# Four graph layers of neighbour attention over 1024 nodes

A Trainium2 kernel in Tile, and a series of changes to it. Each change is traced through the code, then its result is given.

`sparse_path` orders the nodes by degree in `graph`, keeps up to 24 neighbours of each in `lists`, and `slots` turns them into gather indices `idx` and masks `marks`. `project` multiplies node features by the layer weights on the tensor engine and stores rows in DRAM tables, from which each unit of 128 nodes gathers its neighbours. Generators such as `at_once`, `slots`, `loaded` and the tails are interleaved by `next` calls and by `others`, so the code order of instructions follows the yields. Tile adds the waits and hands each tag its `bufs` slots in the order of first writes; most PSUM results of `sparse_path` share the four-slot tag `ps`. `dense_path` is a second formulation with full masks.

## The inputs

The reference program's inputs, by name, type and shape:

~~~text
x: float32 [16, 1024, 128]
adj: int32 [1024, 1024]
L0_gnn_Wq: float32 [128, 128]
L0_gnn_Wk: float32 [128, 128]
L0_gnn_Wv: float32 [128, 128]
L0_gnn_Wo: float32 [128, 128]
L0_gnn_bo: float32 [128]
L0_gnn_ln1_g: float32 [128]
L0_gnn_ln1_b: float32 [128]
L0_gnn_W1: float32 [128, 256]
L0_gnn_b1: float32 [256]
L0_gnn_W2: float32 [256, 128]
L0_gnn_b2: float32 [128]
L0_gnn_ln2_g: float32 [128]
L0_gnn_ln2_b: float32 [128]
L1_gnn_W: float32 [128, 128]
L1_gnn_a_src: float32 [128]
L1_gnn_a_dst: float32 [128]
L1_gnn_ln_gamma: float32 [128]
L1_gnn_ln_beta: float32 [128]
L2_gnn_Wq: float32 [128, 128]
L2_gnn_Wk: float32 [128, 128]
L2_gnn_Wv: float32 [128, 128]
L2_gnn_Wo: float32 [128, 128]
L2_gnn_bo: float32 [128]
L2_gnn_ln1_g: float32 [128]
L2_gnn_ln1_b: float32 [128]
L2_gnn_W1: float32 [128, 256]
L2_gnn_b1: float32 [256]
L2_gnn_W2: float32 [256, 128]
L2_gnn_b2: float32 [128]
L2_gnn_ln2_g: float32 [128]
L2_gnn_ln2_b: float32 [128]
L3_gnn_Wq: float32 [128, 128]
L3_gnn_Wk: float32 [128, 128]
L3_gnn_Wv: float32 [128, 128]
L3_gnn_Wo: float32 [128, 128]
L3_gnn_bo: float32 [128]
L3_gnn_ln1_g: float32 [128]
L3_gnn_ln1_b: float32 [128]
L3_gnn_W1: float32 [128, 256]
L3_gnn_b1: float32 [256]
L3_gnn_W2: float32 [256, 128]
L3_gnn_b2: float32 [128]
L3_gnn_ln2_g: float32 [128]
L3_gnn_ln2_b: float32 [128]
~~~

## The kernel

This version passes the check below. Parts that the changes do not touch are left out, as marked.

~~~python
from contextlib import ExitStack
import numpy as np
import concourse.bacc as bacc
import concourse.bass as bass
import concourse.tile as tile
from concourse import mybir
from concourse._compat import with_exitstack
from concourse.bass_utils import run_bass_kernel_spmd
from concourse.masks import make_identity
F32 = mybir.dt.float32
BF16 = mybir.dt.bfloat16
I32 = mybir.dt.int32
AF = mybir.ActivationFunctionType
ALU = mybir.AluOpType
PSUM = bass.MemoryType.PSUM
DRAM = bass.MemoryType.DRAM
P = 128
D = 128
H = 8
HD = 16
FF = 256
F = FF // P
EPS = 1e-5
SLOPE = 0.2
NEG = -(2.0**100)
FLOOR = -(2.0**99)
TINY = 1e-30
ATTN = ("Wq", "Wk", "Wv", "Wo", "bo", "ln1_g", "ln1_b", "W1", "b1", "W2", "b2", "ln2_g", "ln2_b")
GAT = ("W", "a_src", "a_dst", "ln_gamma", "ln_beta")
LAYERS = (("L0", ATTN), ("L1", GAT), ("L2", ATTN), ("L3", ATTN))
B = 16
N = 1024
T = N // P
GR = 2
G = B // GR
HF = 2
GH = G // HF
ROW = G * D
S = 4
J = P // 32
CAPS = (24, 16, 16) + 12 * (12,) + 15 * (8,) + 2 * (4,)
TOP = max(CAPS)
QUADS = TOP // S
ROUNDS = [[sum(CAPS[t * J + j] > S * r for j in range(J)) for r in range(QUADS)] for t in range(T)]
ROUNDS = [[n for n in ns if n] for ns in ROUNDS]
CHUNK = {}
# ... lines 47 to 50 left out
NC = len(CHUNK)
STEPS = 16
GRAPH_STEPS = 9
AHEAD = 3
LIMIT = 1e25
def rows_of(v, n=P):
    return bass.AP(tensor=v.tensor, offset=v.offset, ap=[[0, n], [1, v.shape[0]]])
@with_exitstack
def sparse_path(ctx: ExitStack, tc: tile.TileContext, a: dict, out: bass.AP, flag):
    nc = tc.nc
    const = ctx.enter_context(tc.tile_pool(name="const", bufs=1))
    dram = ctx.enter_context(tc.tile_pool(name="dram", bufs=1, space=DRAM))
    banks = ctx.enter_context(tc.tile_pool(name="banks", bufs=4, space=PSUM))
    ybanks = ctx.enter_context(tc.tile_pool(name="ybanks", bufs=2, space=PSUM))
    accs = ctx.enter_context(tc.tile_pool(name="accs", bufs=1, space=PSUM))
    def bank(shape):
        return banks.tile(shape, F32, tag="ps", name="ps")
    ident = const.tile([P, P], F32, name="ident")
    make_identity(nc, ident)
    centre = const.tile([P, P], F32, name="centre")
    nc.vector.tensor_scalar(centre, ident, 1.0 / D, None, ALU.subtract)
    rep = const.tile([P, J, S, 32], F32, name="rep")
    nc.gpsimd.memset(rep, 0.0)
    for j in range(J):
# ... lines 75 to 77 left out
        )
    def rep_of(j, whole=False):
        q = slice(0, P) if whole else slice(32 * j, 32 * j + 32)
        return rep[q, j].rearrange("p s n -> p (s n)")
    power = const.tile([P, GH], F32, name="power")
    nc.vector.memset(power, -0.5)
    root = const.tile([P, 1], F32, name="root")
    nc.vector.memset(root, (EPS / D) ** 0.5)
    idx = const.tile([P, 2, T, J, QUADS], I32, name="idx")
    marks = const.tile([P, NC, 32], F32, name="marks")
    places = const.tile([P, GR, HF, T], I32, name="places")
    bad = const.tile([P, T], F32, name="bad")
    seen = const.tile([P, 2, G * H], F32, name="seen")
    nc.gpsimd.memset(seen, 0.0)
    wts = ctx.enter_context(tc.tile_pool(name="wts", bufs=2))
    states = ctx.enter_context(tc.tile_pool(name="states", bufs=2))
    inputs = ctx.enter_context(tc.tile_pool(name="inputs", bufs=4))
    gathers = ctx.enter_context(tc.tile_pool(name="gathers", bufs=AHEAD + 1))
    reps = ctx.enter_context(tc.tile_pool(name="reps", bufs=2))
    ones_ = ctx.enter_context(tc.tile_pool(name="ones_", bufs=1))
    twos = ctx.enter_context(tc.tile_pool(name="twos", bufs=2))
    exps = ctx.enter_context(tc.tile_pool(name="exps", bufs=2))
    scratch = ctx.enter_context(ExitStack())
    s1 = scratch.enter_context(tc.tile_pool(name="s1", bufs=1))
    s3 = scratch.enter_context(tc.tile_pool(name="s3", bufs=3))
    def gather_buffer():
        return gathers.tile([P, max(4 * ROW, J * (ROW + G))], F32, tag="e", name="e")
    little = twos.tile([P, GH * D], F32, tag="y", name="little")
    at = [0]
    def some(*shape, dtype=F32):
        n = at[0]
        at[0] += int(np.prod(shape))
        t = little[:, n : at[0]]
        t = t if dtype == F32 else t.bitcast(dtype)
        return t.rearrange("p (j k) -> p j k", k=shape[-1])
    lists, mark32 = some(T, TOP), some(1, 32)
    val, used = some(J, QUADS), some(J, QUADS)
    val_i, part = some(J, QUADS, dtype=I32), some(J, QUADS, dtype=I32)
    def fetch_edges(fetch):
        edges = s3.tile([P, N], I32, tag="edges", name="edges")
        fetch(edges)
        return edges
    def graph(wide):
        def by_columns(t):
            return fetch_edges(
                lambda e: nc.sync.dma_start(e, a["adj"][t * P : (t + 1) * P, :])
            )
        ahead = [by_columns(t) for t in range(3)]
        yield 0
        iota, values, vs = wide[0][:, :N], wide[0][:, N : 2 * N], wide[0][:, 2 * N : 4 * N]
        junk = wide[1][:, :N]
        sel = wide[1][:T, N : 2 * N].rearrange("k (t n) -> k t n", n=P)
        whole = wide[1][:, 2 * N : 3 * N].bitcast(I32)
        nc.gpsimd.iota(whole, pattern=[[1, N]], base=0, channel_multiplier=0)
        cols_i = s1.tile([P, 2, T], I32, name="cols_i")
        nc.gpsimd.iota(cols_i[:, 0, :], pattern=[[0, T]], base=0, channel_multiplier=1)
        nc.gpsimd.iota(cols_i[:, 1, :], pattern=[[1, T]], base=0, channel_multiplier=0)
        nc.gpsimd.memset(lists, 0.0)
        caps = s1.tile([P, T], F32, name="caps")
        cols = s1.tile([P, 2, T], F32, name="cols")
        nid = s1.tile([P, T], F32, name="nid")
        three = s1.tile([P, T, 3], BF16, name="three")
        deg = s1.tile([P, T], F32, name="deg")
        for t in range(T):
# ... lines 142 to 146 left out
            if t == 2:
                nc.sync.dma_start(caps, a["caps"])
                nc.vector.tensor_copy(cols, cols_i)
                nc.vector.tensor_copy(iota, whole)
# ... lines 151 to 157 left out
                nc.vector.tensor_reduce(
                    mark32.rearrange("p o i -> p (o i)"),
                    ident.rearrange("p (s i) -> p i s", i=32),
                    mybir.AxisListType.X, ALU.add,
# ... lines 162 to 164 left out
            yield 1
        nc.vector.tensor_scalar(three[:, :, 2], deg, 255.0, None, ALU.min)
        def over_partitions(col):
            ps = bank([T, P])
            nc.tensor.transpose(ps, col, ident)
            turn = s1.tile([T, P], F32, tag="turn", name="turn")
            nc.vector.tensor_copy(turn, ps)
            dst = accs.tile([P, HF, GH * D], F32, tag="acc", name="acc")
            dst = dst.rearrange("p h d -> p (h d)")
            for t in range(T):
                nc.tensor.matmul(
                    dst[:, t * P : (t + 1) * P], sel[:, t, :], turn, start=True, stop=True
                )
            return dst
        key = s1.tile([P, T], F32, name="key")
        nc.vector.scalar_tensor_tensor(key, deg, float(N), nid, ALU.mult, ALU.subtract)
        keys = over_partitions(key)
        rank = s1.tile([P, T], F32, name="rank")
# ... lines 183 to 189 left out
        pack = s1.tile([P, T], F32, name="pack")
        nc.vector.tensor_scalar(pack, nid, -1.0, float(2 * N * N + N), ALU.mult, ALU.add)
        nc.vector.scalar_tensor_tensor(pack, rank, -2.0 * N, pack, ALU.mult, ALU.add)
        perm = s1.tile([P, T, N], BF16, name="perm")
# ... lines 194 to 211 left out
        node = s1.tile([P, T], F32, name="node")
        sorted_ = s1.tile([P, T, 3], F32, name="sorted")
# ... lines 214 to 217 left out
        node_i = s1.tile([P, T], I32, name="node_i")
        nc.vector.tensor_copy(node_i, node)
        ahead = []
        def by_position(q):
            return fetch_edges(lambda e: nc.gpsimd.indirect_dma_start(
                out=e, out_offset=None, in_=a["adj"][:, :],
                in_offset=bass.IndirectOffsetOnAxis(ap=node_i[:, q : q + 1], axis=0),
            ))
# ... lines 226 to 232 left out
        low = s1.tile([P, T], F32, name="low")
        nc.vector.tensor_tensor(bad, sorted_[:, :, 2], caps, ALU.is_gt)
        nc.vector.tensor_scalar(low, sorted_[:, :, 2], 1.0, None, ALU.is_lt)
        nc.vector.tensor_tensor(bad, bad, low, ALU.add)
        yield 1
        for q in range(T):
# ... lines 239 to 243 left out
            for k in range(0, top, 8):
                nc.vector.max(lists[:, q, k : k + 8], v)
                if k + 8 < top:
                    last, v = v, vs[:, N:] if k % 16 == 0 else vs[:, :N]
                    nc.vector.match_replace(v, lists[:, q, k : k + 8], last, 0.0)
                yield 1
            if q == 0:
                yield "placed"
    def slots():
        def spread(q):
            ps = bank([P, J, TOP])
            for j in range(J):
                nc.tensor.matmul(
                    ps[:, j, :], rep_of(j, True), lists[:, q, :], start=True, stop=True
                )
            return ps
        ps = spread(0)
        yield
        for q in range(T):
            for s in range(S):
                at = slice(32 * s, 32 * s + 32)
                nc.vector.tensor_copy(
                    val[at], ps[at].rearrange("p j (k s) -> p j k s", s=S)[:, :, :, s]
                )
            if 0 < q < T - 1:
                ps = spread(q + 1)
            def flat(v):
                return v.rearrange("p j k -> p (j k)")
            nc.vector.tensor_copy(flat(val_i), flat(val))
            for k, (by, op) in enumerate(
                ((2 * N - 1, ALU.bitwise_and), (11, ALU.logical_shift_right))
            ):
                nc.vector.tensor_scalar(flat(part), flat(val_i), by, None, op)
                nc.vector.tensor_scalar(
                    flat(idx[:, k, q]), flat(part), -1.0, float(N), ALU.mult, ALU.add
                )
            nc.vector.tensor_scalar(flat(used), flat(val), 0.0, None, ALU.is_gt)
            for r, n in enumerate(ROUNDS[q]):
                c = CHUNK[q, r, 0]
                nc.vector.tensor_tensor(
                    marks[:, c : c + n, :],
                    used[:, :n, r : r + 1].to_broadcast([P, n, 32]),
                    mark32.to_broadcast([P, n, 32]),
                    ALU.mult,
                )
            yield
            if q == 0:
                ps = spread(1)
                yield
    w = {}
    def centred(t, width):
        m = wts.tile([P, width // D], F32, tag=f"mean{width // D}", name="mean")
        rows = t.rearrange("p (f d) -> p f d", d=D)
        nc.vector.tensor_reduce(m, rows, mybir.AxisListType.X, ALU.add)
        nc.vector.tensor_scalar(m, m, 1.0 / D, None, ALU.mult)
        nc.vector.tensor_tensor(
            rows, rows, m.rearrange("p (f o) -> p f o", o=1).to_broadcast([P, width // D, D]),
            ALU.subtract,
        )
    def load_weights(layer):
        t = wts.tile([P, 2 * D], F32, tag="Wkv", name="Wkv")
        nc.sync.dma_start(t[:, :D], a[f"{layer}_gnn_Wk"])
        nc.sync.dma_start(t[:, D:], a[f"{layer}_gnn_Wv"])
        w[layer, "Wkv"] = t
        yield
        for name in ATTN:
            src = a[f"{layer}_gnn_{name}"]
            if name in ("Wq", "Wo", "W1"):
                t = wts.tile([P, src.shape[1]], F32, tag=name, name=name)
                nc.sync.dma_start(t, src)
            elif name == "W2":
                t = wts.tile([P, F, D], F32, tag=name, name=name)
                nc.sync.dma_start(t, src.rearrange("(f p) d -> p f d", p=P))
            elif name == "b1":
                t = wts.tile([P, F], F32, tag=name, name=name)
                with nc.allow_non_contiguous_dma(reason="a bias, once"):
                    nc.sync.dma_start(t, src.rearrange("(f p) -> p f", p=P))
            elif name == "bo":
                t = wts.tile([P, D], F32, tag=name, name=name)
                nc.sync.dma_start(t, rows_of(src))
            elif layer == LAYERS[-1][0] and name.startswith("ln2"):
                t = const.tile([P, D], F32, name=name)
                nc.sync.dma_start(t, rows_of(src))
            elif name.startswith("ln") or name == "b2":
                t = wts.tile([P, 1], F32, tag=name, name=name)
                nc.sync.dma_start(t, src.rearrange("(p o) -> p o", o=1))
            else:
                continue
            w[layer, name] = t
        yield
        centred(w[layer, "Wo"], D)
        centred(w[layer, "bo"], D)
        centred(w[layer, "W2"].rearrange("p f d -> p (f d)"), F * D)
        ps = bank([P, F])
        for f in range(F):
            nc.tensor.matmul(
                ps[:, f : f + 1], w[layer, "W1"][:, f * P : (f + 1) * P], w[layer, "b2"],
                start=True, stop=True,
            )
        nc.vector.tensor_tensor(w[layer, "b1"], w[layer, "b1"], ps, ALU.subtract)
        nc.vector.tensor_tensor(w[layer, "ln1_b"], w[layer, "ln1_b"], w[layer, "b2"], ALU.add)
    wg = const.tile([P, D + 2], F32, name="wg")
    def load_graph_weights():
        for name in GAT[3:]:
            t = const.tile([P, 1], F32, name=name)
            nc.sync.dma_start(t, a[f"L1_gnn_{name}"].rearrange("(p o) -> p o", o=1))
            w["L1", name] = t
        nc.sync.dma_start(wg[:, :D], a["L1_gnn_W"])
        ends = const.tile([P, 2], F32, name="ends")
        for k, name in enumerate(("a_dst", "a_src")):
            nc.sync.dma_start(
                ends[:, k : k + 1], a[f"L1_gnn_{name}"].rearrange("(p o) -> p o", o=1)
            )
        yield
        ps = bank([P, P])
        nc.tensor.transpose(ps, wg[:, :D], ident)
        wgT = wts.tile([P, P], F32, tag="Wo", name="wgT")
        nc.vector.tensor_copy(wgT, ps)
        ps = bank([P, 2])
        nc.tensor.matmul(ps, wgT, ends, start=True, stop=True)
        nc.vector.tensor_copy(wg[:, D:], ps)
        centred(wg[:, :D], D)
    tables = {}
    for l, (_, names) in enumerate(LAYERS):
        for g in range(GR):
            width = 2 * ROW if names is ATTN else ROW + G
            tables[l, g] = dram.tile([N, width], F32, name=f"table{l}{g}")
    kept = {
        (l, g): dram.tile([T, P, HF, GH * P], F32, name=f"kept{l}{g}")
# ... lines 373 to 376 left out
    def project(l, g, t, h, x, kv=None):
        if l:
            nc.sync.dma_start(kept[l, g][t, :, h, :], x.rearrange("p g n -> p (g n)"))
        table = tables[l, g][t * P : (t + 1) * P, :]
        if LAYERS[l][1] is ATTN:
            if kv is None:
                kv = twos.tile([P, 2, GH, D], F32, tag="kv", name="kv")
            for i in range(0, GH, 2):
                ps = bank([P, 2, 2 * D])
                for k in range(2):
                    nc.tensor.matmul(
                        ps[:, k, :], x[:, i + k, :], w[LAYERS[l][0], "Wkv"],
                        start=True, stop=True,
                    )
                nc.scalar.copy(
                    kv[:, :, i : i + 2, :].rearrange("p c g d -> p g c d"),
                    ps.rearrange("p g (c d) -> p g c d", d=D),
                )
                yield
            nc.sync.dma_start(
                table.rearrange("p (c x) -> p c x", c=2)[:, :, h * GH * D : (h + 1) * GH * D],
                kv.rearrange("p c g d -> p c (g d)"),
            )
            return
        kv = twos.tile([P, GH * D + GH], F32, tag="kv", name="kv")
        if h == 0:
            srcs[g, t] = const.tile([P, G], F32, name=f"src{g}{t}")
        for i in range(0, GH, 2):
            ps = bank([P, 2, D + 2])
            for k in range(2):
                nc.tensor.matmul(ps[:, k, :], x[:, i + k, :], wg, start=True, stop=True)
            nc.scalar.copy(
                kv[:, i * D : (i + 2) * D].rearrange("p (g d) -> p g d", d=D), ps[:, :, :D]
            )
            to = GH * D + i
            nc.scalar.copy(
                kv[:, to : to + 2].rearrange("p (g o) -> p g o", o=1), ps[:, :, D : D + 1]
            )
            at = h * GH + i
            nc.scalar.copy(
                srcs[g, t][:, at : at + 2].rearrange("p (g o) -> p g o", o=1), ps[:, :, D + 1 :]
            )
            yield
        nc.sync.dma_start(table[:, h * GH * D : (h + 1) * GH * D], kv[:, : GH * D])
        nc.sync.dma_start(table[:, ROW + h * GH : ROW + (h + 1) * GH], kv[:, GH * D :])
    def normed(y):
        z = twos.tile([P, GH, D], F32, tag="o", name="z")
        total = smalls.tile([P, GH], F32, tag="total", name="total")
        for i in range(GH):
            nc.scalar.activation(
                z[:, i, :], y[:, i, :], AF.Square, scale=D**-0.5, bias=root,
                accum_out=total[:, i : i + 1],
            )
        yield
        rstd = smalls.tile([P, GH], F32, tag="rstd", name="rstd")
        nc.gpsimd.tensor_tensor(rstd, total, power, ALU.pow)
        yield
        for i in range(GH):
            nc.scalar.activation(z[:, i, :], y[:, i, :], AF.Copy, scale=rstd[:, i : i + 1])
        return z
    def turned(z, dst, gain=None, shift=None):
        ps = bank([P, GH, P])
        for i in range(GH):
            nc.tensor.transpose(ps[:, i, :], z[:, i, :], ident)
        if gain is None:
            nc.scalar.copy(dst, ps)
        else:
            nc.scalar.activation(dst, ps, AF.Identity, bias=shift, scale=gain)
    def over_graphs(v):
        return v.rearrange("p (o d) -> p o d", o=1).to_broadcast([P, GH, D])
    def finish(l, g, t, h, z, gain, shift):
        if l + 1 < len(LAYERS):
            xn = states.tile([P, GH, P], F32, tag="xT", name="xT")
            turned(z, xn, gain, shift)
            yield
            yield from project(l + 1, g, t, h, xn)
            return
        o = twos.tile([P, GH, D], F32, tag="kv", name="outs")
        nc.gpsimd.tensor_tensor(o, z, over_graphs(gain), ALU.mult)
        nc.gpsimd.tensor_tensor(o, o, over_graphs(shift), ALU.add)
        nc.gpsimd.indirect_dma_start(
            out=out.rearrange("n (k c) -> (n k) c", k=GR * HF),
            out_offset=bass.IndirectOffsetOnAxis(ap=places[:, g, h, t : t + 1], axis=0),
            in_=o.rearrange("p g d -> p (g d)"), in_offset=None,
        )
    def attention_tail(l, g, t, h, o):
        layer = LAYERS[l][0]
        p = {n: w[layer, n] for n in ATTN if (layer, n) in w}
        xt = xs[l, g, t][:, h]
        for _ in range(h):
            yield
        oT = twos.tile([P, GH, P], F32, tag="oT", name="oT")
        turned(o, oT)
        yield
        ps = ybanks.tile([P, GH, D], F32, tag="yps", name="yps")
        for i in range(GH):
            nc.tensor.matmul(ps[:, i, :], oT[:, i, :], p["Wo"], start=True, stop=False)
            nc.tensor.matmul(ps[:, i, :], xt[:, i, :], centre, start=False, stop=True)
        yield
        y = twos.tile([P, GH, D], F32, tag="y", name="y")
        nc.vector.tensor_tensor(y, ps, over_graphs(p["bo"]), ALU.add)
        yield
        z = yield from normed(y)
        yield
        x1 = twos.tile([P, GH, P], F32, tag="oT", name="x1")
        turned(z, x1, p["ln1_g"], p["ln1_b"])
        yield
        f1 = ones_.tile([P, F, GH * P], F32, tag="f1", name="f1")
        for f in range(F):
            ps = bank([P, GH * P])
            nc.tensor.matmul(
                ps, p["W1"][:, f * P : (f + 1) * P], x1.rearrange("p g n -> p (g n)"),
                start=True, stop=True,
            )
            nc.scalar.activation(f1[:, f, :], ps, AF.Relu, bias=p["b1"][:, f : f + 1])
        yield
        ps = ybanks.tile([P, GH, D], F32, tag="yps", name="yps")
# ... lines 494 to 504 left out
    def graph_tail(l, g, t, h, o):
        for _ in range(h):
            yield
        ps = ybanks.tile([P, GH, D], F32, tag="yps", name="yps")
        for i in range(GH):
            nc.tensor.matmul(ps[:, i, :], xs[l, g, t][:, h, i, :], centre, start=True, stop=True)
        yield
        y = twos.tile([P, GH, D], F32, tag="y", name="y")
        nc.vector.tensor_tensor(y, o, ps, ALU.add)
        yield
        z = yield from normed(y)
        yield
        yield from finish(l, g, t, h, z, w["L1", "ln_gamma"], w["L1", "ln_beta"])
    def natural(g, t, h, rows, kv=None):
        xn = states.tile([P, GH, P], F32, tag="xT", name="xT")
        turned(rows, xn)
        yield
        yield from project(0, g, t, h, xn, kv)
    def columns(g, h, n=1):
        at = (g * HF + h) * GH * D
        return slice(at, at + n * GH * D)
    def at_leisure(g):
        def fetch(k):
            rows = ones_.tile([P, GH, D], F32, tag="xg", name="xg")
            if k < T * HF:
                nc.sync.dma_start(
                    rows.rearrange("p g d -> p (g d)"),
                    a["x"][k // HF * P : (k // HF + 1) * P, columns(g, k % HF)],
                )
            return rows
        rows = fetch(0)
        yield
        for k in range(T * HF):
            steps = natural(g, k // HF, k % HF, rows)
            next(steps)
            rows = fetch(k + 1)
            yield
            yield from steps
    def at_once(g):
        spare = reps.tile([P, J, ROW], F32, tag="qr", name="spare")
        def fetch(t):
            if t < T:
                nc.sync.dma_start(
                    spare[:, t % J, :], a["x"][t * P : (t + 1) * P, columns(g, 0, HF)]
                )
        for t in range(3):
            fetch(t)
        yield
        for t in range(T):
            fetch(t + 3)
            rows = spare[:, t % J, :].rearrange("p (h g d) -> p h g d", h=HF, g=GH)
            both = []
            for h in range(HF):
                kv = None
                if h:
                    kv = exponents()[:, : 2 * GH * D].rearrange("p (c g d) -> p c g d", c=2, g=GH)
                both.append(natural(g, t, h, rows[:, h], kv))
            while both:
                advance(both)
                yield
    def exponents():
        return exps.tile([P, max(map(sum, ROUNDS)) * G * H], F32, tag="ex", name="ex")
    units = [(l, g, t) for l in range(len(LAYERS)) for g in range(GR) for t in range(T)]
    parts = []
    for u, (l, g, t) in enumerate(units):
        many = 2 if LAYERS[l][1] is ATTN else J
        for r, n in enumerate(ROUNDS[t]):
            for j in range(0, n, many):
                parts.append((u, r, j, min(many, n - j)))
    es, prs, exs, qs, ofs, accums = {}, {}, {}, {}, {}, {}
    def is_attention(u):
        return LAYERS[units[u][0]][1] is ATTN
    def loaded(u):
        if u >= len(units):
            return
        l, g, t = units[u]
        xs[units[u]] = inputs.tile([P, HF, GH, P], F32, tag="x", name="x")
        if l == 0:
            for h in range(HF):
                if u:
                    rows = ones_.tile([P, GH, D], F32, tag="q", name="rows")
                else:
                    rows = twos.tile([P, GH, D], F32, tag="o", name="rows")
                nc.gpsimd.indirect_dma_start(
                    out=rows.rearrange("p g d -> p (g d)"), out_offset=None,
                    in_=a["x"].rearrange("n (k c) -> (n k) c", k=GR * HF),
                    in_offset=bass.IndirectOffsetOnAxis(ap=places[:, g, h, t : t + 1], axis=0),
                )
                yield
                turned(rows, xs[units[u]][:, h])
            yield
            return
        nc.sync.dma_start(
            xs[units[u]].rearrange("p h g n -> p (h g n)"),
            kept[l, g][t].rearrange("p h c -> p (h c)"),
        )
    def queries(u):
        l, g, t = units[u]
        if not is_attention(u):
            ps = bank([P, J, G])
            for j in range(J):
                nc.tensor.matmul(ps[:, j, :], rep_of(j, True), srcs[g, t], start=True, stop=True)
            ofs[u] = smalls.tile([P, J, G], F32, tag="of", name="of")
            nc.scalar.copy(ofs[u], ps)
            return
        qs[u] = reps.tile([P, J, ROW], F32, tag="qr", name="qr")
        for h in range(HF):
            q = ones_.tile([P, GH * D], F32, tag="q", name="q")
            ps = bank([P, GH, D])
            for i in range(GH):
                nc.tensor.matmul(
                    ps[:, i, :], xs[l, g, t][:, h, i, :], w[LAYERS[l][0], "Wq"],
                    start=True, stop=True,
                )
            nc.scalar.copy(q, ps.rearrange("p g d -> p (g d)"))
            yield
            pss = []
            for j in range(J):
                ps = bank([P, GH * D])
                nc.tensor.matmul(ps, rep_of(j), q[32 * j : 32 * j + 32], start=True, stop=True)
                pss.append(ps)
            for j in range(J):
                nc.scalar.copy(qs[u][:, j, h * GH * D : (h + 1) * GH * D], pss[j])
            yield
# ... lines 629 to 648 left out
    def products(i):
        u, r, j, n = parts[i]
        prs[i] = [prods.tile([P, 2, ROW], F32, tag="pr", name="pr")]
        nc.vector.tensor_tensor(
            prs[i][0][:, :n, :], es[i][:, :n, :ROW], qs[u][:, j : j + n, :], ALU.mult
        )
    def exponentials(i):
# ... lines 656 to 658 left out
        sc = smalls.tile([P, es[i].shape[1], G * heads], F32, tag="sc", name="sc")
# ... lines 660 to 679 left out
    def weighted(i, k0):
# ... lines 681 to 686 left out
        if not is_attention(u):
            prs.setdefault(i, []).append(prods.tile([P, 2, ROW], F32, tag="pr", name="pr"))
# ... lines 689 to 697 left out
    def last_round(t, j):
        return max(r for r, n in enumerate(ROUNDS[t]) if n > j)
    def summed(i):
# ... lines 701 to 704 left out
        if u not in accums:
            accums[u] = accs.tile([P, HF, GH * D], F32, tag="acc", name="acc")
# ... lines 707 to 718 left out
    def divided(u):
# ... lines 720 to 729 left out
        both = smalls.tile([P, 2, G * heads], F32, tag="both", name="both")
# ... lines 731 to 733 left out
        for h in range(HF):
            o = twos.tile([P, GH, D], F32, tag="o", name="o")
# ... lines 736 to 742 left out
            )
            tails.append((attention_tail if heads > 1 else graph_tail)(l, g, t, h, o))
        n = G * heads
        nc.gpsimd.tensor_tensor(seen[:, :, :n], seen[:, :, :n], both, ALU.add)
    tails = []
    fronts = []
    slow = []
    def advance(gens):
        for gen in list(gens):
            if next(gen, "end") == "end":
                gens.remove(gen)
    pace = [0.0, 0.0]
    def others():
        pace[0] += pace[1]
        while pace[0] >= 1.0:
            advance(tails)
            pace[0] -= 1.0
        for gens in (fronts or slow,):
            if gens and next(gens[0], "end") == "end":
                gens.pop(0)
    with tc.manual_schedule():
        wide = [gather_buffer() for _ in range(AHEAD + 1)]
        setup, entry, weights = graph(wide), at_once(0), load_weights("L0")
        next(setup)
        next(weights)
        next(entry)
        for e in wide[1::-1] + wide[2:]:
            nc.gpsimd.memset(e, 0.0)
        more = [weights, load_graph_weights()]
        rest = slots()
        for i, room in enumerate(setup):
            if i == T:
                for gen in more:
                    next(gen)
            if room == "placed":
                for gen in (loaded(0), queries(0)):
                    for _ in gen:
                        next(entry, None)
                next(rest)
                next(rest)
            elif room:
                next(entry, None)
        for _ in entry:
            pass
        scratch.close()
        prods = ctx.enter_context(tc.tile_pool(name="prods", bufs=4))
        smalls = ctx.enter_context(tc.tile_pool(name="smalls", bufs=3))
        slow.append(at_leisure(1))
        for i in range(AHEAD):
            gathered(i)
        fronts.extend([rest, loaded(1)] + more)
        closing = None
        begun = 0
        for i in range(len(parts) + 1):
            here = i < len(parts)
            u = parts[i][0] if here else len(units)
            if here:
                l = units[u][0]
# ... lines 801 to 852 left out
    fine = smalls.tile([P, 2, G * H], F32, tag="both", name="fine")
    nc.vector.tensor_scalar(fine, seen, LIMIT, None, ALU.is_lt)
    counts = const.tile([P, 3], F32, name="counts")
# ... lines 856 to 859 left out
    one = const.tile([P, 1], F32, name="one")
# ... lines 861 to 865 left out
def dense_path(ctx: ExitStack, tc: tile.TileContext, a: dict, out: bass.AP):
# ... lines 867 to 870 left out
    HS = 32
    G = 2
    J = H // G
    W = 512
    NW = N // W
    TW = W // P
    assert NW == 2
    const = ctx.enter_context(tc.tile_pool(name="const", bufs=1))
    two = ctx.enter_context(tc.tile_pool(name="two", bufs=2))
    nodes = ctx.enter_context(tc.tile_pool(name="nodes", bufs=4))
    one = ctx.enter_context(tc.tile_pool(name="one", bufs=1))
    probs = ctx.enter_context(tc.tile_pool(name="probs", bufs=4))
    small = ctx.enter_context(tc.tile_pool(name="small", bufs=4))
    big = ctx.enter_context(tc.tile_pool(name="big", bufs=3, space=PSUM))
    sm = ctx.enter_context(tc.tile_pool(name="sm", bufs=2, space=PSUM))
    def bank(shape, dtype=F32):
        return sm.tile(shape, dtype, tag="sm", name="ps")
    def rows(v, n=P):
        return bass.AP(tensor=v.tensor, offset=v.offset, ap=[[0, n], [1, v.shape[0]]])
    def over_nodes(t):
        return t.rearrange("p (o d) -> p o d", o=1).to_broadcast([P, T, D])
    ident = const.tile([P, P], F32, name="ident")
    make_identity(nc, ident)
    identb = const.tile([P, P], BF16, name="identb")
    nc.vector.tensor_copy(identb, ident)
    behind = const.tile([P, 1], F32, name="behind")
# ... lines 897 to 899 left out
    power = const.tile([P, T], F32, name="power")
    nc.vector.memset(power, -0.5)
    tops, vals = [], []
    for i in range(2):
        t = const.tile([P, T, G, P], F32, name=f"top{i}")
        nc.gpsimd.memset(t, 0.0)
        tops.append(t)
        v = const.tile([P, T, H, HS], F32, name=f"val{i}")
# ... lines 908 to 910 left out
    mask = const.tile([P, T, N], BF16, name="mask")
    maskT = const.tile([P, T, N], BF16, name="maskT")
    for t in range(T):
        edges = probs.tile([P, N], I32, tag="p", name="edges")
# ... lines 915 to 922 left out
    for layer, names in LAYERS:
        for name in names:
            src = a[f"{layer}_gnn_{name}"]
            tag = f"{layer}{name}"
            if name in ("Wq", "Wk"):
                t = const.tile([P, G, J, HS], F32, name=tag)
# ... lines 929 to 934 left out
            elif name in ("Wv", "Wo", "W", "W1"):
                t = const.tile([P, src.shape[1]], F32, name=tag)
                nc.sync.dma_start(t, src)
            elif name == "W2":
                t = const.tile([P, F, D], F32, name=tag)
                nc.sync.dma_start(t, src.rearrange("(f p) d -> p f d", p=P))
            elif name == "b1":
                t = const.tile([P, F], F32, name=tag)
                with nc.allow_non_contiguous_dma(reason="a bias, once"):
                    nc.sync.dma_start(t, src.rearrange("(f p) -> p f", p=P))
            elif name == "a_src":
                t = const.tile([P, 1], F32, name=tag)
                nc.sync.dma_start(t, src.rearrange("(p o) -> p o", o=1))
            elif name == "a_dst":
                c = const.tile([P, 1], F32, name=tag + "c")
                nc.sync.dma_start(c, src.rearrange("(p o) -> p o", o=1))
                t = const.tile([P, P], F32, name=tag)
                nc.vector.tensor_copy(t, c.to_broadcast([P, P]))
            else:
                t = const.tile([P, D], F32, name=tag)
                nc.sync.dma_start(t, rows(src))
            w[layer, name] = t
    def transposed(src, dst):
        for i in range(NW):
            ps = bank([P, TW, P])
            for k in range(TW):
                nc.tensor.transpose(ps[:, k, :], src[:, i * TW + k, :], ident)
            nc.scalar.copy(dst[:, i * W : (i + 1) * W], ps.rearrange("p k n -> p (k n)"))
    def layer_norm(y, gain, shift, dst):
        mv = small.tile([P, T, 2], F32, tag="mv", name="mv")
        for t in range(T):
            st = small.tile([P, 6], F32, tag="st", name="st")
            nc.vector.bn_stats(st, y[:, t, :])
            nc.vector.bn_aggr(mv[:, t, :], st)
        rstd = small.tile([P, T], F32, tag="rstd", name="rstd")
# ... lines 970 to 977 left out
    def attention(p, xr, i):
        top, val = tops[i % 2], vals[i % 2]
        xT = one.tile([P, N], F32, tag="xT", name="xT")
        transposed(xr, xT)
        xb = one.tile([P, T, D], F32, tag="xb", name="xb")
        nc.gpsimd.tensor_tensor(xb, xr, over_nodes(p["bo"]), ALU.add)
        q = two.tile([P, G, N], F32, tag="q", name="q")
        k = two.tile([P, G, N], F32, tag="k", name="k")
# ... lines 986 to 1009 left out
        for t in range(T):
            for g in range(G):
                so_far = small.tile([P, J], F32, tag="so_far", name="so_far")
                for c in range(NW):
                    cols = slice(c * W, (c + 1) * W)
                    s = [big.tile([P, 2, W], F32, tag="big", name="s") for _ in range(J // 2)]
# ... lines 1016 to 1039 left out
        o = one.tile([P, T, D], F32, tag="o", name="o")
        for g in range(G):
            for c in range(NW):
# ... lines 1043 to 1045 left out
                def scores(t):
                    s = [big.tile([P, 2, W], F32, tag="big", name="s") for _ in range(J // 2)]
# ... lines 1048 to 1057 left out
                    for half in range(J // 2):
                        e[t, half] = probs.tile([P, 2, W], F32, tag="p", name="e")
# ... lines 1060 to 1069 left out
                sums = two.tile([P, W], F32, tag="sums", name="sums")
# ... lines 1071 to 1076 left out
                rec = small.tile([P, TW, J, 1], F32, tag="rec", name="rec")
# ... lines 1078 to 1086 left out
        oT = one.tile([P, N], F32, tag="oT", name="oT")
        transposed(o, oT)
        y = one.tile([P, T, D], F32, tag="y", name="y")
# ... lines 1090 to 1099 left out
        x1 = one.tile([P, T, D], F32, tag="oT", name="x1")
        layer_norm(y, p["ln1_g"], p["ln1_b"], x1)
        x1T = one.tile([P, N], F32, tag="x1T", name="x1T")
        transposed(x1, x1T)
        nc.gpsimd.tensor_tensor(x1, x1, over_nodes(p["b2"]), ALU.add)
        f1 = one.tile([P, F, N], F32, tag="f1", name="f1")
# ... lines 1106 to 1113 left out
        y = one.tile([P, T, D], F32, tag="y", name="y")
# ... lines 1115 to 1126 left out
        xn = nodes.tile([P, T, D], F32, tag="x", name="x")
        layer_norm(y, p["ln2_g"], p["ln2_b"], xn)
        return xn
    def graph_attention(p, xr, i):
        xT = one.tile([P, N], F32, tag="xT", name="xT")
        transposed(xr, xT)
        h = one.tile([P, T, D], F32, tag="o", name="h")
        hT = one.tile([P, N], F32, tag="oT", name="hT")
        to = one.tile([P, N], F32, tag="x1T", name="to")
# ... lines 1136 to 1155 left out
        of = small.tile([P, T], F32, tag="of", name="of")
        nc.vector.tensor_copy(of, ps)
        y = one.tile([P, T, D], F32, tag="y", name="y")
        for t in range(T):
            s = probs.tile([P, N], F32, tag="p", name="s")
            nc.scalar.activation(s, to, AF.Identity, bias=of[:, t : t + 1])
            nc.vector.scalar_tensor_tensor(s, s, SLOPE, s, ALU.mult, ALU.max)
            m = small.tile([P, 1], F32, tag="m", name="m")
# ... lines 1164 to 1167 left out
            neg = small.tile([P, 1], F32, tag="neg", name="neg")
            nc.vector.tensor_scalar(neg, m, -1.0, None, ALU.mult)
            total = small.tile([P, 1], F32, tag="total", name="total")
            e = probs.tile([P, N], F32, tag="p", name="e")
            nc.scalar.activation(e, s, AF.Exp, bias=neg, accum_out=total)
            eT = two.tile([P, T, P], F32, tag="eT", name="eT")
# ... lines 1174 to 1182 left out
            rec = small.tile([P, 1], F32, tag="rec1", name="rec")
# ... lines 1184 to 1189 left out
        xn = nodes.tile([P, T, D], F32, tag="x", name="x")
        layer_norm(y, p["ln_gamma"], p["ln_beta"], xn)
        return xn
    with tc.For_i(0, B, 2) as b0:
        xr = []
        for b in range(2):
            t = nodes.tile([P, T, D], F32, tag="x", name="x")
# ... lines 1197 to 1210 left out
def kernel(**inputs):
    nc = bacc.Bacc("TRN2", target_bir_lowering=False, num_devices=1, dynamic_dma_scratch_size=8192)
    arrays, aps = {}, {}
    def given(name, v):
        v = np.ascontiguousarray(v)
        arrays[f"in_{name}"] = v
        aps[name] = nc.dram_tensor(
            f"in_{name}", v.shape, mybir.dt.from_np(v.dtype), kind="ExternalInput"
        ).ap()
# ... lines 1220 to 1224 left out
    out = nc.dram_tensor("out", [N, B * D], F32, kind="ExternalOutput").ap()
    with tile.TileContext(nc) as tc:
        with tc.tile_pool(name="last", bufs=1) as last:
            flag = last.tile([1, 1], I32, name="flag")
# ... lines 1229 to 1235 left out
~~~

## The check

Each version is built for the chip and then run in the instruction-level simulator with its race detector on. The run must end, and the outputs must be finite and agree with the reference within bounds. A version can fail by a data race (a PSUM bank conflict among them), a semaphore race, a deadlock, NaN or inf, wrong values, a read of memory that it has not written, or a refusal by the build. The simulator fills memory that was never written with NaN and refuses most reads of bytes that still belong to an earlier tile. Tile gives a tile its slot at its first write; tiles of one tag take their slots in the order in which the code first writes them, while other ready work may be reordered; a deadlock over slots is found when the kernel is built.

## Change 1, to the kernel above

~~~diff
--- before.py
+++ after.py
@@ -584,7 +584,7 @@
                 if u:
                     rows = ones_.tile([P, GH, D], F32, tag="q", name="rows")
                 else:
-                    rows = twos.tile([P, GH, D], F32, tag="o", name="rows")
+                    rows = states.tile([P, GH, D], F32, tag="xT", name="rows")
                 nc.gpsimd.indirect_dma_start(
                     out=rows.rearrange("p g d -> p (g d)"), out_offset=None,
                     in_=a["x"].rearrange("n (k c) -> (n k) c", k=GR * HF),
~~~

The change takes the first unit's `rows` in `loaded` from tag `xT` of `states` instead of tag `o` of `twos`. Two things are to be checked: whether the last read of each earlier `xT` tile can run before the write that needs its slot, with `entry` advanced in between, and whether `rows` keeps its gathered data until `turned` has read it.

`states` has two slots for tag `xT`. One trip of `at_once` takes four `next(entry)`: in the first both `natural` generators write an `xT` tile, in the second and third `project` reads it at `i` 0 and, for the last time, at `i` 2, and the fourth only stores. Before `yield "placed"` the printed yields advance `entry` eight times in the `t` loop, once before the `q` loop and three times at `q` 0, where `CAPS` reaches 24. By that count those are three whole trips, so `loaded(0)` starts between two.

The first `rows` takes a slot and `loaded` yields. `entry` writes a new pair of `xT` tiles, the second once `turned` has read `rows`. Both slots are now the pair's, and the second gather needs one. The pair's last reads write `ps` tiles in the trip's third step. Tag `ps` is first written in code order, and `turned` of the second `rows` stands before that step. It reads the data still waiting for a slot, so the circle closes.

The first `rows` keeps its slot until its transposes have read it; the second is never filled.

Verdict: it deadlocks.

Result: the version deadlocked.

~~~text
DeadlockException: Deadlock detected!
Tile rows_551 (needed by I-554, InstDMACopy from kernel.py::588) is waiting for a slot of tag 'xT' of pool 'states' (bufs=2); all of that tag's slots are held by xT_531, xT_538.
If the tiles on a line above must be live at the same time, raise bufs= for their tag or give some of them another tag.
  line 1226, in kernel: with tile.TileContext(nc) as tc:
~~~

## Change 2, to the kernel above

~~~diff
--- before.py
+++ after.py
@@ -287,9 +287,6 @@
                     ALU.mult,
                 )
             yield
-            if q == 0:
-                ps = spread(1)
-                yield
     w = {}
     def centred(t, width):
         m = wts.tile([P, width // D], F32, tag=f"mean{width // D}", name="mean")
~~~

The change removes from `slots` the separate `spread(1)` after the first position and the yield that followed it. Two things are to be checked: whether `ps` holds the spread of `lists[:, q, :]` for every `q` when `val` is copied from it, and whether the remaining yields of `rest` leave `idx` and `marks` written before the gathers and sums that read them.

`slots` fills `ps` with `spread(0)` before its loop. At `q` 0 the work on `val`, `idx` and `marks` starts from that tile, and the condition `if 0 < q < T - 1:` is false, so `ps` stays what it was. With `ps = spread(1)` gone, nothing rebinds the name before `q` 1. There `val[at]` is copied from `ps` again, which still holds `lists[:, 0, :]`, since a tile keeps its slot until its last read. Only then does `ps = spread(q + 1)` load position 2, and from `q` 2 to 7 list and position agree.

So `idx[:, k, 1]` and the `marks` of position 1 describe the neighbours of position 0: 128 nodes attend over the wrong rows.

As for the yields, the two `next(rest)` at `"placed"` still run `spread(0)` and the body of `q` 0, before the first `gathered(i)`. Each later position is written one `next` sooner, after `setup` has filled all of `lists`. The indices are in time and finite, but one block of them is wrong, and every layer carries the error on.

Verdict: it gives wrong values.

Result: the version gave wrong values.

~~~text
output 0 (16, 1024, 128): relative error 1.924e-01 (under 2e-2 is asked for); farthest at (0, 520, 114): 1.4260823726654053 for -1.1742708683013916
~~~

## Change 3, to the kernel above

~~~diff
--- before.py
+++ after.py
@@ -102,17 +102,17 @@
     s3 = scratch.enter_context(tc.tile_pool(name="s3", bufs=3))
     def gather_buffer():
         return gathers.tile([P, max(4 * ROW, J * (ROW + G))], F32, tag="e", name="e")
-    little = twos.tile([P, GH * D], F32, tag="y", name="little")
-    at = [0]
-    def some(*shape, dtype=F32):
-        n = at[0]
-        at[0] += int(np.prod(shape))
-        t = little[:, n : at[0]]
-        t = t if dtype == F32 else t.bitcast(dtype)
+    def little(shape, tag, dtype=F32):
+        t = twos.tile([P, GH * D], F32, tag=tag, name="little")
+        n = int(np.prod(shape[1:]))
+        t = t[:, :n] if dtype == F32 else t.bitcast(dtype)[:, :n]
         return t.rearrange("p (j k) -> p j k", k=shape[-1])
-    lists, mark32 = some(T, TOP), some(1, 32)
-    val, used = some(J, QUADS), some(J, QUADS)
-    val_i, part = some(J, QUADS, dtype=I32), some(J, QUADS, dtype=I32)
+    lists = little([P, T, TOP], "y")
+    val = little([P, J, QUADS], "y")
+    used = little([P, J, QUADS], "oT")
+    val_i = little([P, J, QUADS], "oT", I32)
+    part = little([P, J, QUADS], "o", I32)
+    mark32 = little([P, 1, 32], "o")
     def fetch_edges(fetch):
         edges = s3.tile([P, N], I32, tag="edges", name="edges")
         fetch(edges)
@@ -265,7 +265,7 @@
                 nc.vector.tensor_copy(
                     val[at], ps[at].rearrange("p j (k s) -> p j k s", s=S)[:, :, :, s]
                 )
-            if 0 < q < T - 1:
+            if q + 1 < T:
                 ps = spread(q + 1)
             def flat(v):
                 return v.rearrange("p j k -> p (j k)")
@@ -287,9 +287,6 @@
                     ALU.mult,
                 )
             yield
-            if q == 0:
-                ps = spread(1)
-                yield
     w = {}
     def centred(t, width):
         m = wts.tile([P, width // D], F32, tag=f"mean{width // D}", name="mean")
@@ -584,7 +581,7 @@
                 if u:
                     rows = ones_.tile([P, GH, D], F32, tag="q", name="rows")
                 else:
-                    rows = twos.tile([P, GH, D], F32, tag="o", name="rows")
+                    rows = states.tile([P, GH, D], F32, tag="xT", name="rows")
                 nc.gpsimd.indirect_dma_start(
                     out=rows.rearrange("p g d -> p (g d)"), out_offset=None,
                     in_=a["x"].rearrange("n (k c) -> (n k) c", k=GR * HF),
~~~

The change splits `little` into six tiles over tags `y`, `oT` and `o`, has `slots` call `spread(q + 1)` at every position but the last, and moves the first `rows` to `xT`. Two things are to be checked: whether the six tiles are released before later tiles of their tags need the slots, and whether `lists[:, q + 1, :]` is filled before `spread(q + 1)` reads it.

Tags `y`, `oT` and `o` have two slots each and receive two of the six tiles each. `rows` has left tag `o`, so at `"placed"` the six need no other tile's slot.

At `"placed"` only `lists[:, 0, :]` is filled. The second `next(rest)` runs the body of `q` 0 with `ps = spread(q + 1)`, which reads `lists[:, 1, :]` as the zeros of the memset. Position 1 would have no `used` slot. That fault shows only when the kernel runs; the build meets tag `xT` first.

`states` has two `xT` slots. The printed yields before `"placed"`, 8 + 1 + 3, make whole four-step trips of `at_once`. The first `rows` takes a slot; the next `entry` step writes two `xT` tiles, the second after `turned` has read `rows`. The second `rows` now needs a slot of that pair. The pair's last reads, `project` at `i` 2, write `ps` tiles two steps later, behind the `ps` of `turned` for the second `rows`, and one tag is first written in code order. Those transposes read the `rows` that waits: a closed circle.

Verdict: it deadlocks.

Result: the version deadlocked.

~~~text
DeadlockException: Deadlock detected!
Tile rows_556 (needed by I-559, InstDMACopy from kernel.py::585) is waiting for a slot of tag 'xT' of pool 'states' (bufs=2); all of that tag's slots are held by xT_536, xT_543.
If the tiles on a line above must be live at the same time, raise bufs= for their tag or give some of them another tag.
  line 1223, in kernel: with tile.TileContext(nc) as tc:
~~~
